# A change to a kernel

A Trainium2 kernel in raw Bass. Each change is traced through the code before it is run; then its result is given, and at the end why.

## The inputs

From the reference program:

~~~python
kernel_name = 'mk_flamingo_gated_d2_seqx_r8_6de8d7'
~~~

The reference program's inputs, by name, type and shape:

~~~text
x: float32 [16, 128, 256]
ctx_2048: float32 [16, 128, 256]
mask_Bx1x2048_fk1: float32 [16, 1, 256]
g_xattn: float32 [2]
g_ffn: float32 [2]
L0_xattn_time_decay: float32 [256]
L0_xattn_time_first: float32 [256]
L0_ffn_gate_w: float32 [704, 256]
L0_ffn_up_w: float32 [704, 256]
L0_ffn_down_w: float32 [256, 704]
L0_ffn_gate_s: float32 [704]
L0_ffn_up_s: float32 [704]
L0_ffn_down_s: float32 [256]
L1_xattn_Wq: float32 [128, 128]
L1_xattn_bq: float32 [128]
L1_xattn_Wk: float32 [128, 128]
L1_xattn_bk: float32 [128]
L1_xattn_Wv: float32 [128, 128]
L1_xattn_bv: float32 [128]
L1_ffn_Wg: float32 [256, 8]
L1_ffn_W1: float32 [8, 256, 352]
L1_ffn_W3: float32 [8, 256, 352]
L1_ffn_W2: float32 [8, 352, 256]
L1_ffn_sw1: float32 [256, 352]
L1_ffn_sw3: float32 [256, 352]
L1_ffn_sw2: float32 [352, 256]
~~~

## The kernel

This version passes the check below. Parts that the changes do not touch are left out, as marked.

~~~python
from contextlib import ExitStack
import concourse.bass as bass
from concourse import mybir
fp32 = mybir.dt.float32
bf16 = mybir.dt.bfloat16
u32 = mybir.dt.uint32
ALU = mybir.AluOpType
ACT = mybir.ActivationFunctionType
AX = mybir.AxisListType
P = 128
B, C = 16, 256
NG, GB = 4, 4
# ... lines 13 to 15 left out
HEADS, HD = 16, 8
T = 256
NE, EH = 8, 352
NH = -(-EH // P)
CAP = B * P // NE
SLOTS = NE * CAP
NEG = 1000000.0
EPS = 1e-5
STACK = 60
def width(i, n):
    return min(P, n - i * P)
class Chain:
    def __init__(self, eng, sem, start=0):
        self.eng, self.sem, self.start, self.n = eng, sem, start, 0
    def do(self, ins):
        ins.then_inc(self.sem, 1)
        self.n += 1
        return self.n
    def wait(self, n=None):
# ... lines 35 to 44 stand in the diff
    ct = ctx.rearrange("b p c -> p b c")
    ot = out.rearrange("b p c -> p b c")
    with ExitStack() as keep:
# ... lines 48 to 55 left out
        tg = sb("tg", [P, 4])
# ... lines 57 to 70 left out
        maskT = sb("maskT", [P, 2, B])
        zeros = sb("zeros", [P, 2 * (C + 1)])
# ... lines 73 to 92 left out
        s_alone = {e: sem(f"s_alone_{e}") for e in ("sp", "dve", "pe", "pool")}
        def alone(eng):
            eng.sem_inc(s_alone[{nc.sync: "sp", nc.vector: "dve", nc.tensor: "pe", nc.gpsimd: "pool"}[eng]], 1)
# ... lines 96 to 114 left out
        def power_step(eng, n, s_var, s_rstd, nth):
            eng.wait_ge(s_var, nth)
            eng.tensor_tensor(rstd[:, 0:n], veps[:, 0:n], neghalf[:, 0:n], ALU.pow).then_inc(s_rstd, 1)
# ... lines 118 to 147 left out
        with ExitStack() as part:
            wkv = part.enter_context(ExitStack())
            def sbp(name, shape, dt=fp32):
                return sb(name, shape, dt, part)
            def sbw(name, shape, dt=fp32):
                return sb(name, shape, dt, wkv)
            def semp(name):
                return sem(name, part)
# ... lines 156 to 171 left out
            upos = sbw("upos", [P, 2])
            uneg = sbw("uneg", [P, 2])
            steps01 = sbw("steps01", [P, GB, P])
            DEC = sbw("DEC", [P, 2, GT])
# ... lines 176 to 182 stand in the diff
            PA = sbw("PA", [P, 2, GB, P])
            PB = sbw("PB", [P, 2, GB, P])
            SA = sbw("SA", [P, 2, GT])
            SB = sbw("SB", [P, 2, GT])
# ... lines 187 to 343 left out
            def dve_h(dve, ch, g, i):
# ... lines 345 to 348 left out
                dve.scalar_tensor_tensor(out=HP[0:m, i, :], in0=H1[0:m, i % 2, :], scalar=hgu[0:m, i:i + 1],
                                         in1=bank[2 * (i % 2) + 1][0:m, :], op0=ALU.mult,
                                         op1=ALU.mult).then_inc(s_h, 1)
# ... lines 352 to 365 left out
            def dve_x2(dve, g, DB, ks=(0, 1)):
                for k in ks:
                    dve.wait_ge(s_dn, 1 + 2 * g + k + 1)
# ... lines 369 to 375 stand in the diff
                    for primed_sem in at_one:
                        sp.sem_inc(primed_sem, 1)
                    def load_x(g):
                        sp.dma_start(X[:, bass.ds(GB * g, GB), :], xt[:, bass.ds(GB * g, GB), :]).then_inc(s_x, 16)
                    def load_ctx(g):
                        sp.dma_start(CV[:, :, :], ct[:, bass.ds(GB * g, GB), :]).then_inc(s_c, 16)
# ... lines 382 to 392 left out
                    with nc.allow_non_contiguous_dma(reason="small vectors"):
# ... lines 394 to 396 left out
                        for dst, src in small:
                            sp.dma_start(dst, src).then_inc(s_ld, 16)
# ... lines 399 to 404 left out
                    for dst, src in ((wk[:], wkT), (wv[:], wvT),
# ... lines 406 to 410 left out
                        sp.dma_start(dst, src).then_inc(s_late, 16)
                    with sp.Fori(1, NG) as g:
                        sp.wait_ge(s_vT, 1 + 2 * g)
# ... lines 414 to 425 stand in the diff
                    dz = dispatched[0:SLOTS, :].rearrange("(p a b) c -> a p (b c)", p=P, b=2)
                    for a in range(N_ZERO):
                        sp.dma_start(dz[a], zeros[:, :]).then_inc(s_zero, 16)
                    cz = combined[1:, :].rearrange("(p a b) c -> a p (b c)", p=P, b=2)
                    for a in range(N_ZERO):
                        sp.dma_start(cz[a], zeros[:, 0:2 * C]).then_inc(s_zero, 16)
                    sp.wait_ge(s_mst, 16 * N_ROWS)
                    sp.wait_ge(s_zero, 2 * 16 * N_ZERO)
                @block.scalar
                def _(act):
                    act.wait_ge(s_ld, 16 * N_SMALL)
                    act.activation(tg[:], gates[:], ACT.Tanh).then_inc(s_act0, 1)
# ... lines 438 to 504 left out
                def _(dve):
# ... lines 506 to 552 left out
                    before = ch.n
# ... lines 554 to 569 left out
                    dve.wait_ge(s_x2, 1 + 2 * (NG - 1))
            wkv.close()
            with ExitStack() as att:
                def sbp(name, shape, dt=fp32):
                    return sb(name, shape, dt, att)
# ... lines 575 to 582 stand in the diff
                Z3 = sbp("Z3", [P, T])
                QK = sbp("QK", [P, 2 * T])
                PARTS = sbp("PARTS", [P, 6, T], bf16)
                VF = sbp("VF", [P, 2, P])
                MX = sbp("MX", [P, 2, HEADS, 2])
                NM = sbp("NM", [2 * HEADS, P])
                NP = sbp("NP", [2 * HEADS, 3, P], bf16)
# ... lines 590 to 597 stand in the diff
                a_dve = semp("a_dve")
                a_pool = semp("a_pool")
                a_var = semp("a_var")
                a_rstd = semp("a_rstd")
                a_z3 = semp("a_z3")
                a_proj = semp("a_proj")
                a_qk = semp("a_qk")
# ... lines 605 to 607 left out
                a_scr = semp("a_scr")
                a_mscr = semp("a_mscr")
                a_vps = semp("a_vps")
                a_vf = semp("a_vf")
                a_vp = semp("a_vp")
                a_s = semp("a_s")
                a_red = semp("a_red")
                a_mxT = semp("a_mxT")
                a_nm = semp("a_nm")
                a_np = semp("a_np")
                a_st = semp("a_st")
                a_exp = semp("a_exp")
                a_pv = semp("a_pv")
                a_av = semp("a_av")
                a_yT = semp("a_yT")
# ... lines 623 to 634 stand in the diff
                    return g + (k + ahead) // GB, (k + ahead) % GB
                def later(count):
                    return not isinstance(count, int) or count > 0
                def pe_proj_k(pe, g, k):
                    pe.wait_ge(a_cx[k], 32 * (g + 1))
                    pe.matmul(MISC[:, T:2 * T], wk[:], CX[:, k, :], start=True, stop=True)
                def pe_proj_q(pe, g, k):
                    pe.wait_ge(a_z3, GB * g + k + 1)
                    pe.matmul(MISC[:, 0:T], wq[:], Z3[:], start=True, stop=True).then_inc(a_proj, 1)
                def pe_v(pe, k):
                    for st in range(2):
# ... lines 646 to 677 stand in the diff
                        pe.wait_ge(a_vp, b + 1)
                        if later(b):
                            pe.wait_ge(a_av, b)
                    grp = 0 if i < 3 else 1
                    pe.wait_ge(a_exp, 8 * b + 2 * i + st + 1)
# ... lines 683 to 687 left out
                def pe_yT(pe, b):
                    pe.wait_ge(a_av, b + 1)
                    for tt in range(2):
                        for grp in range(2):
                            last = pe.transpose(MISC[:, (2 * tt + grp) * P:(2 * tt + grp + 1) * P],
                                                AV[:, grp, tt * P:(tt + 1) * P], ident[:])
                    last.then_inc(a_yT, 1)
# ... lines 695 to 699 left out
                def dve_stats(dve, ch, b, step):
# ... lines 701 to 706 left out
                    else:
                        ch.wait()
                        dve.tensor_scalar(veps[:, 0:1], mv[:, 0:1, 1], EPS, None, ALU.add).then_inc(a_var, 1)
                LN_COUNT = lambda b: 1 if isinstance(b, int) and b < GB else b - 2
                def dve_z3(dve, b):
                    n = b if isinstance(b, int) and b < GB else 0
                    dve.wait_ge(a_rstd, LN_COUNT(b))
                    if later(b):
                        dve.wait_ge(a_proj, b)
                    dve.tensor_scalar(Z3[:], xb(b), mv[:, n, 0:1], rstd[:, n:n + 1], ALU.subtract, ALU.mult).then_inc(a_z3, 1)
                def dve_vf(dve, b):
                    dve.wait_ge(a_vps, b + 1)
                    if later(b):
# ... lines 720 to 731 stand in the diff
                    dve.wait_ge(a_yT, b + 1)
                    den_a = yt[:, :, 0, :].rearrange("p t (j r) -> p t j r", j=4)[:, :, :, 0:27]\
                        .rearrange("p t j (i r) -> p t j i r", r=9)[:, :, :, :, 8]
                    den_b = yt[:, :, 1, :].rearrange("p t (j r) -> p t j r", j=4)[:, :, :, 8]
                    ch.do(dve.reciprocal(RD[:, :, :, 3], den_b))
                    for tt in range(2):
# ... lines 738 to 746 stand in the diff
                        dst = YA[:, tt, :].rearrange("p (j i d) -> p j i d", j=4, i=4)
                        src = yt[:, tt, 0, :].rearrange("p (j r) -> p j r", j=4)[:, :, 0:27]\
                            .rearrange("p j (i r) -> p j i r", r=9)[:, :, :, 0:8]
                        ch.do(dve.tensor_tensor(dst[:, :, 0:3, :], src,
                                                RD[:, tt, :, 0:3].unsqueeze(3).broadcast_to([P, 4, 3, 8]), ALU.mult))
                    dst = YA[:, :, :].rearrange("p t (j i d) -> p t j i d", j=4, i=4)[:, :, :, 3, :]
                    src = yt[:, :, 1, :].rearrange("p t (j r) -> p t j r", j=4)[:, :, :, 0:8]
                    dve.tensor_tensor(dst, src, RD[:, :, :, 3].unsqueeze(3).broadcast_to([P, 2, 4, 8]), ALU.mult)\
                        .then_inc(a_ya, 1)
                def dve_x3(dve, b):
                    dve.wait_ge(a_yo, b + 1)
                    dve.tensor_tensor(xb(b), xb(b), MISC[:, 0:T], ALU.add).then_inc(a_x3, 1)
# ... lines 759 to 761 left out
                def act_qk(act, b):
                    act.wait_ge(a_proj, b + 1)
                    if later(b):
                        act.wait_ge(a_rest, 2 * b)
                    for c in range(2):
                        act.activation(QK[:, c * T:(c + 1) * T], MISC[:, c * T:(c + 1) * T], ACT.Identity,
                                       bias=bqk[:, c:c + 1]).then_inc(a_qk, 1)
                def act_part(act, b, r):
# ... lines 770 to 776 stand in the diff
                def act_nm(act, b):
                    act.wait_ge(a_mxT, b + 1)
                    if later(b):
                        act.wait_ge(a_np, b)
                    act.activation(NM[:], MISC[0:2 * HEADS, 0:P], ACT.Copy, scale=-1.0).then_inc(a_nm, 1)
                def act_exp(act, g, k, i, st):
                    n = 8 * (GB * g + k) + 2 * i + st
                    act.wait_ge(a_st, n + 1)
                    if later(n - 3):
                        act.wait_ge(a_pv, n - 3)
                    act.activation(PT[:, i % 2, st, :, :].rearrange("p j t -> p (j t)"), TBK[st], ACT.Exp)\
                        .then_inc(a_exp, 1)
# ... lines 789 to 791 left out
                def pool_masked(pool, g, k):
                    pool.wait_ge(a_qk, 2 * (GB * g + k) + 2)
                    pool.wait_ge(a_cx[k], 32 * (g + 1))
                    pool.tensor_tensor(QK2, QK2, MB[:, k, :].unsqueeze(1).broadcast_to([P, 2, T]), ALU.mult).then_inc(a_masked, 1)
                def pool_rest(pool, b, r):
                    pool.wait_ge(a_part, 2 * b + r + 1)
                    pool.tensor_tensor(QK2 if r == 0 else part_of(2), QK2, part_of(r), ALU.subtract).then_inc(a_rest, 1)
                def pool_vp(pool, g, k):
# ... lines 800 to 803 left out
                    for st in range(2):
                        for i in range(4):
                            lo = 9 * i if i < 3 else 0
                            dst = VP[:, k, st, :, :].rearrange("p (j i) c -> p j i c", i=4)[:, :, i, lo:lo + 8]
                            src = VF[:, st, :].rearrange("p (j i d) -> p j i d", j=4, i=4)[:, :, i, :]
# ... lines 809 to 811 left out
                def pool_np(pool, pch, b):
                    pool.wait_ge(a_nm, b + 1)
                    if later(b):
                        pool.wait_ge(a_mscr, 16 * b)
                    nil = zeros[0:2 * HEADS, 0:P]
                    for r in range(2):
                        if r > 0:
                            pch.wait()
                        pch.do(pool.tensor_tensor(NP[:, r, :], NM[:], nil, ALU.add))
                        pch.wait()
                        last = pool.tensor_tensor(NM[:] if r == 0 else NP[:, 2, :], NM[:], NP[:, r, :], ALU.subtract)
                        if r == 0:
# ... lines 824 to 859 stand in the diff
                    alone(sp)
                    sp.dma_start(max_scr[k % 2].rearrange("r p c -> p r c"), NP[:, :, :]).then_inc(a_mscr, 16)
# ... lines 862 to 930 stand in the diff
                        act_qk(act, 0)
                        act_part(act, 0, 0)
                        for i in range(NI):
                            act_tanh(act, G3, i)
                            if i == 0:
                                act_part(act, 0, 1)
                            elif i > 1:
                                act_part(act, i // 2, i % 2)
                            if i in (1, 3):
# ... lines 940 to 945 stand in the diff
                            if p == 1 and there(b, -1):
# ... lines 947 to 963 stand in the diff
                            pool_rest(pool, b, 0)
                            pool_rest(pool, b, 1)
                            if b == 0:
                                pch.do(pool.memset(VP[:, :, :, :, :], 0.0))
                                pch.wait()
                                for i in range(4):
                                    c = 9 * i + 8 if i < 3 else 8
                                    pch.do(pool.memset(VP[:, :, :, :, :].rearrange("p s a (j i) c -> p (s a) j i c", i=4)[:, :, :, i, c],
# ... lines 972 to 997 stand in the diff
                            if b > 0:
                                pe.wait_ge(a_vf, b)
                            pe_proj_k(pe, 0, b)
                            pe_proj_q(pe, 0, b)
                        def values(b):
                            pe.wait_ge(a_qk, 2 * b + 2)
                            pe_v(pe, b)
# ... lines 1005 to 1012 stand in the diff
                                pe_mxT(pe, 0, 0)
                            if (b, p) == (1, 3):
                                pe.wait_ge(a_nm, 1)
                                pe_proj_k(pe, 0, AHEAD_V)
                                pe_proj_q(pe, 0, AHEAD_V)
                        pe_z2T(pe, G3)
                        for i in range(NI):
# ... lines 1020 to 1029 left out
                            elif i > 0:
                                project(i // 2)
                        for t in range(GB):
# ... lines 1033 to 1081 stand in the diff
                        ln4 = Chain(dve, m_ln)
# ... lines 1083 to 1096 stand in the diff
                            dve_h1(dve, fch, G3, i)
                            dve_h(dve, fch, G3, i)
                            if i % 2 == 1:
                                dve_vf(dve, i // 2)
                            elif i > 0:
                                dve_z3(dve, i // 2 + 1)
                        reduces(0, 4, 16)
                        dve_x2(dve, G3, DB, (0,))
# ... lines 1105 to 1133 stand in the diff
                            if tail(b, p) in range(LN4 + 1, LN4 + 1 + G3):
# ... lines 1135 to 1143 stand in the diff
            def semp(name):
                return sem(name, part)
# ... lines 1146 to 1217 left out
            with nc.Block() as block:
# ... lines 1219 to 1450 left out
                def _(dve):
# ... lines 1452 to 1526 left out
                    before = ch.n
# ... lines 1528 to 1587 left out
~~~

## The check

Each version is built for the chip and then run in the instruction-level simulator with its race detector on. The run must end, and the outputs must be finite and agree with the reference within bounds. A version can fail by a data race, a semaphore race, a deadlock, NaN or inf, wrong values, a read of memory that it has not written, or a refusal by the build. The simulator fills memory that was never written with NaN and refuses most reads of bytes that still belong to an earlier tile.

## Change 1, to the kernel above

~~~diff
--- before.py
+++ after.py
@@ -35,10 +35,8 @@
         self.eng.wait_ge(self.sem, self.start + (self.n if n is None else n))
 def flamingo_kernel(nc, x, ctx, mask, g_xattn, g_ffn, time_decay, time_first, gate_wT, up_wT, down_wT,
                     gate_s, up_s, down_s, wqT, bq, wkT, bk, wvT, bv, Wg, W1, W3, W2, sw1, sw3, sw2, out):
-    stack_scr = nc.dram_tensor("stack_scr", [2, 6, P, T], bf16).ap()
+    stack_scr = nc.dram_tensor("stack_scr", [B, 2, STACK * HEADS, T], bf16).ap()
     max_scr = nc.dram_tensor("max_scr", [2, 3, 2 * HEADS, P], bf16).ap()
-    qrow_scr = nc.dram_tensor("qrow_scr", [B, 12, T], bf16).ap()
-    krow_scr = nc.dram_tensor("krow_scr", [B, 12, T], bf16).ap()
     dispatched = nc.dram_tensor("dispatched", [SLOTS + B * P, C + 1], fp32).ap()
     combined = nc.dram_tensor("combined", [1 + B * P, C], fp32).ap()
     xt = x.rearrange("b p c -> p b c")
@@ -176,7 +174,7 @@
             mrow = sbw("mrow", [B, T])
             mtmp = sbw("mtmp", [B, 3, T])
             mparts = sbw("mparts", [B, 3, 3, T], bf16)
-            onesb = sbw("onesb", [6, T], bf16)
+            onesb = sbw("onesb", [B, T], bf16)
             Z1 = sbw("Z1", [P, GB, C])
             EA = sbw("EA", [P, 2, GB, P])
             EB = sbw("EB", [P, 2, GB, P])
@@ -369,7 +367,7 @@
                     xs = X[:, bass.ds(GB * g + 2 * k, 2), :].rearrange("p b c -> p (b c)")
                     dve.scalar_tensor_tensor(out=xs, in0=DB[k][:, :], scalar=tg[:, 2:3], in1=xs,
                                              op0=ALU.mult, op1=ALU.add).then_inc(s_x2, 1)
-            N_SMALL, N_ROWS, N_ZERO = 13, 9, SLOTS // P // 2
+            N_SMALL, N_ROWS, N_ZERO = 13, 14, SLOTS // P // 2
             with nc.Block() as block:
                 @block.sync
                 def _(sp):
@@ -414,12 +412,20 @@
                         load_x(g)
                         load_ctx(g)
                     sp.wait_ge(s_mp, 1)
-                    every = lambda part, n: mparts[:, part[0], part[1], :].unsqueeze(1).broadcast_to([B, n, T])
-                    rows = [(qrow_scr[:, 0:3, :], every((0, 0), 3)), (qrow_scr[:, 3:5, :], every((0, 1), 2)),
-                            (qrow_scr[:, 5:6, :], every((0, 2), 1)), (qrow_scr[:, 6:9, :], mparts[:, 1, :, :]),
-                            (qrow_scr[:, 9:12, :].rearrange("b r t -> b (r t)"), zeros[0:B, 0:3 * T // 2].bitcast(bf16)),
-                            (krow_scr[:, 0:3, :], mparts[:, 2, :, :]), (krow_scr[:, 3:5, :], mparts[:, 2, 0:2, :]),
-                            (krow_scr[:, 5:6, :], every((2, 0), 1)), (krow_scr[0, 6:12, :], onesb[:])]
+                    def mask_rows(side, lo, hi):
+                        return stack_scr[:, side, (48 + lo) * HEADS:(48 + hi) * HEADS, :]
+                    def same(row, n):
+                        return row.unsqueeze(1).broadcast_to([B, n * HEADS, T])
+                    def each(part, r):
+                        return same(mparts[:, part, r, :], 1)
+                    nil = zeros[0:B, 0:T // 2].bitcast(bf16)
+                    rows = [(mask_rows(0, 0, 3), same(mparts[:, 0, 0, :], 3)), (mask_rows(0, 3, 5), same(mparts[:, 0, 1, :], 2)),
+                            (mask_rows(0, 5, 6), each(0, 2)),
+                            (mask_rows(0, 6, 7), each(1, 0)), (mask_rows(0, 7, 8), each(1, 1)), (mask_rows(0, 8, 9), each(1, 2)),
+                            (mask_rows(0, 9, 12), same(nil, 3)),
+                            (mask_rows(1, 0, 1), each(2, 0)), (mask_rows(1, 1, 2), each(2, 1)), (mask_rows(1, 2, 3), each(2, 2)),
+                            (mask_rows(1, 3, 4), each(2, 0)), (mask_rows(1, 4, 5), each(2, 1)),
+                            (mask_rows(1, 5, 6), each(2, 0)), (mask_rows(1, 6, 12), same(onesb[:, :], 6))]
                     assert len(rows) == N_ROWS
                     for dst, src in rows:
                         sp.dma_start(dst, src).then_inc(s_mst, 16)
@@ -575,8 +581,8 @@
                 def semp(name):
                     return sem(name, att)
                 NS = GB
-                QA = sbp("QA", [P, NS, HEADS, T], bf16)
-                KA = sbp("KA", [P, NS, HEADS, T], bf16)
+                HALF = HEADS // 2
+                QKA = sbp("QKA", [P, NS, 2, HALF, T], bf16)
                 VP = sbp("VP", [P, NS, 2, HEADS, 32])
                 CX = sbp("CX", [P, NS, T])
                 MB = sbp("MB", [P, NS, T])
@@ -590,8 +596,7 @@
                 AV = sbp("AV", [P, 2, T])
                 RD = sbp("RD", [P, 2, 4, 4])
                 YA = sbp("YA", [P, 2, P])
-                a_zero = [semp(f"a_zero{k}") for k in range(NS)]
-                a_ones = [semp(f"a_ones{k}") for k in range(NS)]
+                maskG = sbp("maskG", [P, 2, B])
                 a_cx = [semp(f"a_cx{k}") for k in range(NS)]
                 a_qa = [semp(f"a_qa{k}") for k in range(NS)]
                 a_mx = [semp(f"a_mx{k}") for k in range(NS)]
@@ -623,12 +628,12 @@
                 a_ya = semp("a_ya")
                 a_yo = semp("a_yo")
                 a_x3 = semp("a_x3")
+                a_mg = semp("a_mg")
                 SBK = [bank[0], bank[1]]
                 TBK = [psum[:, 2 * 512:4 * 512], psum[:, 4 * 512:6 * 512]]
                 PVB, MISC = bank[6], bank[7]
                 PT = HP[:, :, :].rearrange("p (a s q) (r t) -> p a s (q r) t", a=2, s=2, r=2)
                 AHEAD_S, AHEAD_V, AHEAD_Q = 2, 3, 4
-                TURN = 6
                 def xb(b):
                     return X[:, bass.ds(b, 1), :].rearrange("p b c -> p (b c)")
                 def at(g, k, ahead):
@@ -646,32 +651,61 @@
                         last = pe.matmul(MISC[:, st * P:(st + 1) * P], CX[:, k, st * P:(st + 1) * P], wv[:],
                                          start=True, stop=True)
                     last.then_inc(a_vps, 1)
+                def rows_of(h):
+                    lo = 64 * (h // HALF)
+                    return slice(lo, lo + STACK), h % HALF
+                def head_of(n):
+                    return n // 2 + HALF * (n % 2)
+                def score(pe, k, n, tt, SBK):
+                    rows, h = rows_of(head_of(n))
+                    return pe.matmul(SBK[n % 2][:, tt * T:(tt + 1) * T], QKA[rows, k, 0, h, tt * P:(tt + 1) * P],
+                                     QKA[rows, k, 1, h, :], start=True, stop=True)
+                def score_T(pe, k, i, st, j):
+                    rows, h = rows_of(4 * j + i)
+                    return pe.matmul(TBK[st][:, j * T:(j + 1) * T], QKA[rows, k, 1, h, st * P:(st + 1) * P],
+                                     QKA[rows, k, 0, h, :], start=True, stop=True)
+                def score_bank(pe, g, k, n):
+                    b = GB * g + k
+                    if n == 0:
+                        pe.wait_ge(a_qa[k], 32 * (g + 1))
+                    if later(HEADS * b + n - 1):
+                        pe.wait_ge(a_red, HEADS * b + n - 1)
+                def turned_bank(pe, g, k, i, st):
+                    n = 8 * (GB * g + k) + 2 * i + st
+                    if i == 0 and st == 0:
+                        pe.wait_ge(a_mx[k], 32 * (g + 1))
+                    if later(n - 1):
+                        pe.wait_ge(a_exp, n - 1)
                 def pe_scores(pe, g, k, p, SBK=SBK):
-                    b = GB * g + k
-                    if p == 0:
-                        pe.wait_ge(a_qa[k], 16 * N_FILL * (g + 1))
-                    for h in (2 * p, 2 * p + 1):
-                        if later(HEADS * b + h - 1):
-                            pe.wait_ge(a_red, HEADS * b + h - 1)
-                        for tt in range(2):
-                            last = pe.matmul(SBK[h % 2][:, tt * T:(tt + 1) * T], QA[:, k, h, tt * P:(tt + 1) * P],
-                                             KA[:, k, h, :], start=True, stop=True)
-                        last.then_inc(a_s, 1)
+                    score_bank(pe, g, k, 2 * p)
+                    score_bank(pe, g, k, 2 * p + 1)
+                    for tt in range(2):
+                        for n in (2 * p, 2 * p + 1):
+                            last = score(pe, k, n, tt, SBK)
+                            if tt == 1:
+                                last.then_inc(a_s, 1)
+                def pe_scoresT(pe, g, k, i, st):
+                    turned_bank(pe, g, k, i, st)
+                    for j in (0, 2, 1, 3):
+                        last = score_T(pe, k, i, st, j)
+                    last.then_inc(a_st, 1)
+                def pe_both(pe, to_score, to_turn, p):
+                    i, st = p // 2, p % 2
+                    score_bank(pe, *to_score, 2 * p)
+                    score(pe, to_score[1], 2 * p, 0, SBK)
+                    turned_bank(pe, *to_turn, i, st)
+                    score_T(pe, to_turn[1], i, st, 2)
+                    score(pe, to_score[1], 2 * p, 1, SBK).then_inc(a_s, 1)
+                    score_T(pe, to_turn[1], i, st, 3)
+                    score_bank(pe, *to_score, 2 * p + 1)
+                    score(pe, to_score[1], 2 * p + 1, 0, SBK)
+                    score_T(pe, to_turn[1], i, st, 0)
+                    score(pe, to_score[1], 2 * p + 1, 1, SBK).then_inc(a_s, 1)
+                    score_T(pe, to_turn[1], i, st, 1).then_inc(a_st, 1)
                 def pe_mxT(pe, g, k):
                     pe.wait_ge(a_red, HEADS * (GB * g + k + 1))
                     pe.transpose(MISC[0:2 * HEADS, 0:P], MX[:, k % 2, :, :].rearrange("p h t -> p (h t)"),
                                  ident[:]).then_inc(a_mxT, 1)
-                def pe_scoresT(pe, g, k, i, st):
-                    n = 8 * (GB * g + k) + 2 * i + st
-                    if i == 0 and st == 0:
-                        pe.wait_ge(a_mx[k], 16 * (g + 1))
-                    if later(n - 1):
-                        pe.wait_ge(a_exp, n - 1)
-                    for j in range(4):
-                        h = 4 * j + i
-                        last = pe.matmul(TBK[st][:, j * T:(j + 1) * T],
-                                         KA[:, k, h, st * P:(st + 1) * P], QA[:, k, h, :], start=True, stop=True)
-                    last.then_inc(a_st, 1)
                 def pe_pv(pe, g, k, i, st):
                     b = GB * g + k
                     if i == 0 and st == 0:
@@ -720,12 +754,12 @@
                         dve.wait_ge(a_vp, b)
                     dve.tensor_tensor(VF[:, :, :], MISC[:, 0:T].rearrange("p (s c) -> p s c", s=2),
                                       bvb[:, :].unsqueeze(1).broadcast_to([P, 2, P]), ALU.add).then_inc(a_vf, 1)
-                def dve_reduce(dve, g, k, h, SBK=SBK):
+                def dve_reduce(dve, g, k, n, SBK=SBK):
                     b, par = GB * g + k, k % 2
-                    if h == 0 and later(b - 1):
+                    if n == 0 and later(b - 1):
                         dve.wait_ge(a_mxT, b - 1)
-                    dve.wait_ge(a_s, HEADS * b + h + 1)
-                    dve.tensor_reduce(MX[:, par, h, :], SBK[h % 2][:, :].rearrange("p (a s) -> p a s", a=2),
+                    dve.wait_ge(a_s, HEADS * b + n + 1)
+                    dve.tensor_reduce(MX[:, par, head_of(n), :], SBK[n % 2][:, :].rearrange("p (a s) -> p a s", a=2),
                                       axis=AX.X, op=ALU.max).then_inc(a_red, 1)
                 yt = MISC[:, :].rearrange("p (t g c) -> p t g c", t=2, g=2)
                 def dve_sums(dve, ch, b):
@@ -738,9 +772,8 @@
                         ch.do(dve.reciprocal(RD[:, tt, :, 0:3], den_a[:, tt]))
                 def dve_factors(dve, ch, b):
                     ch.wait()
-                    for tt in range(2):
-                        rd = RD[:, tt, :, :].rearrange("p j i -> p (j i)")
-                        ch.do(dve.tensor_scalar(rd, rd, maskT[:, tt, bass.ds(b, 1)], tg[:, 1:2], ALU.mult, ALU.mult))
+                    rd = RD[:, :, :, :].rearrange("p t j i -> p t (j i)")
+                    ch.do(dve.tensor_tensor(rd, rd, maskG[:, :, bass.ds(b, 1)].broadcast_to([P, 2, HEADS]), ALU.mult))
                 def dve_y(dve, ch, b):
                     ch.wait()
                     for tt in range(2):
@@ -770,7 +803,7 @@
                     if r == 0:
                         act.wait_ge(a_masked, b + 1)
                         if later(b):
-                            act.wait_ge(a_scr, 16 * b)
+                            act.wait_ge(a_scr, 16 * N_STORE * b)
                     else:
                         act.wait_ge(a_rest, 2 * b + 1)
                     act.activation(part_of(r), QK2, ACT.Copy).then_inc(a_part, 1)
@@ -824,36 +857,31 @@
                             pch.do(last)
                     last.then_inc(a_np, 1)
                 NP_STEPS = 3
-                N_FILL = 8
+                N_STORE = 6
                 def sp_ctx(sp, g, k):
                     sp.dma_start(CX[:, k, :], ctx[bass.ds(GB * g + k, 1), :, :].rearrange("b p c -> (b p) c")).then_inc(a_cx[k], 16)
                     sp.dma_start(MB[:, k, :], mask[bass.ds(GB * g + k, 1), :].broadcast_to([P, T])).then_inc(a_cx[k], 16)
-                def sp_rows(sp, g, k):
-                    b = GB * g + k
-                    if later(b - 2):
-                        sp.wait_ge(a_s, HEADS * (b - 1) + 1)
-                        alone(sp)
-                    rows = lambda scr_, n: scr_[bass.ds(b, 1), 0:n, :].rearrange("b r t -> (b r) t").unsqueeze(1)\
-                        .broadcast_to([n, HEADS, T])
-                    sp.dma_start(QA[48:60, k, :, :], rows(qrow_scr, 12)).then_inc(a_qa[k], 16)
-                    sp.dma_start(KA[48:54, k, :, :], rows(krow_scr, 6)).then_inc(a_qa[k], 16)
                 def sp_store(sp, g, k):
                     b = GB * g + k
                     sp.wait_ge(a_rest, 2 * b + 2)
                     alone(sp)
-                    if later(b - 1):
-                        gg, kk = at(g, k, -2)
-                        sp.wait_ge(a_qa[kk], 16 * N_FILL * (gg + 1))
-                    sp.dma_start(stack_scr[k % 2].rearrange("r c t -> c r t"), PARTS[:, :, :]).then_inc(a_scr, 16)
+                    to = stack_scr[bass.ds(b, 1), :, 0:6 * P, :].rearrange("o q (r c) t -> (o c) q r t", c=P)
+                    for side, block, parts in ((0, 0, (0, 3)), (1, 0, (3, 6)), (0, 3, (0, 2)), (1, 3, (4, 6)),
+                                               (0, 5, (0, 1)), (1, 5, (5, 6))):
+                        lo, hi = parts
+                        dst, src = to[:, side, block:block + hi - lo, :], PARTS[:, lo:hi, :]
+                        sp.dma_start(dst, src).then_inc(a_scr, 16)
                 def sp_fill(sp, g, k):
-                    sp.wait_ge(a_scr, 16 * (GB * g + k + 1))
+                    b = GB * g + k
+                    sp.wait_ge(a_scr, 16 * N_STORE * (b + 1))
                     alone(sp)
-                    scr = stack_scr[k % 2]
-                    for dst, parts, row in ((QA, (0, 3), 0), (KA, (3, 6), 0), (QA, (0, 2), 24), (KA, (4, 6), 24),
-                                            (QA, (0, 1), 40), (KA, (5, 6), 40)):
-                        lo, hi = parts
-                        sp.dma_start(dst[row:row + HD * (hi - lo), k, :, :],
-                                     scr[lo:hi, :, :].rearrange("r (d h) t -> (r d) h t", d=HD)).then_inc(a_qa[k], 16)
+                    if later(b - 3):
+                        sp.wait_ge(a_s, HEADS * (b - 1) + 1)
+                        alone(sp)
+                    scr = stack_scr[bass.ds(b, 1), :, :, :].rearrange("o q (r f h) t -> f (o r) q (h t)", f=2, h=HALF)
+                    for half in range(2):
+                        sp.dma_start(QKA[64 * half:64 * half + STACK, k, :, :, :].rearrange("p q h t -> p q (h t)"),
+                                     scr[half]).then_inc(a_qa[k], 16)
                 def sp_max_store(sp, g, k):
                     b = GB * g + k
                     sp.wait_ge(a_np, b + 1)
@@ -862,69 +890,72 @@
                 def sp_max_fill(sp, g, k):
                     sp.wait_ge(a_mscr, 16 * (GB * g + k + 1))
                     alone(sp)
-                    sp.dma_start(QA[57:60, k, :, :], max_scr[k % 2].rearrange("r (h t) c -> r h (t c)", t=2))\
-                      .then_inc(a_mx[k], 16)
+                    for half in range(2):
+                        lo = 64 * half + STACK - 3
+                        sp.dma_start(QKA[lo:lo + 3, k, 0, :, :],
+                                     max_scr[k % 2, :, HEADS * half:HEADS * (half + 1), :].rearrange("r (h t) c -> r h (t c)", t=2))\
+                          .then_inc(a_mx[k], 16)
                 def tail(b, p):
                     return 8 * (b - (B - 2)) + p if isinstance(b, int) and b >= B - 2 else None
                 def there(b, ahead=0):
                     return not isinstance(b, int) or 0 <= b + ahead < B
-                def turns(eng, slot, start, group):
-                    for p in range(TURN):
-                        slot(start, 0, 0, p)
-                    def turn(ch, g, k):
-                        for p in range(TURN, 8):
-                            slot(ch, g, k, p)
-                        for p in range(TURN):
-                            slot(ch, *at(g, k, 1), p)
-                    with eng.Fori(0, NG - 1) as g:
-                        ch = group(g)
+                def turns(eng, slot, ch, sem_, per_batch):
+                    for k in range(GB):
+                        for p in range(8):
+                            slot(ch, 0, k, p)
+                    after = ch.n if ch else 0
+                    group = lambda g: Chain(eng, sem_, after + per_batch * GB * (g - 1)) if ch else None
+                    with eng.Fori(1, NG - 1) as g:
+                        ch_g = group(g)
                         for k in range(GB):
-                            turn(ch, g, k)
-                    ch = group(NG - 1)
+                            for p in range(8):
+                                slot(ch_g, g, k, p)
+                    ch_g = group(NG - 1)
                     for k in range(GB):
-                        turn(ch, NG - 1, k)
+                        for p in range(8):
+                            slot(ch_g, NG - 1, k, p)
+                    for p in range(8):
+                        slot(ch_g, NG, 0, p)
                 PRO = [bank[4], bank[5]]
                 DB = [bank[2], bank[3]]
                 G3 = NG - 1
                 LN4, TURN4 = 3, 9
-                def zero(eng, stacked, k):
-                    eng.memset(stacked[:, k, :, :].rearrange("p h t -> p (h t)").bitcast(fp32), 0.0).then_inc(a_zero[k], 1)
                 with nc.Block() as block:
                     @block.sync
                     def _(sp):
                         for k in range(GB):
                             sp_ctx(sp, 0, k)
                         for b in range(AHEAD_V):
-                            sp.wait_ge(a_zero[b], 2)
-                            sp.dma_start(KA[54:60, b, :, :], krow_scr[0, 6:12, :].unsqueeze(1).broadcast_to([6, HEADS, T]))\
-                              .then_inc(a_ones[b], 16)
-                            sp_rows(sp, 0, b)
                             sp_store(sp, 0, b)
                             sp_fill(sp, 0, b)
-                        sp.wait_ge(a_zero[GB - 1], 2)
-                        sp.dma_start(KA[54:60, GB - 1, :, :], krow_scr[0, 6:12, :].unsqueeze(1).broadcast_to([6, HEADS, T]))\
-                          .then_inc(a_ones[GB - 1], 16)
+                            if b == 0:
+                                sp.wait_ge(a_vps, 1)
+                                alone(sp)
+                                sp_ctx(sp, 1, 0)
                         sp_max_store(sp, 0, 0)
                         sp_max_fill(sp, 0, 0)
-                        def sp_batch(g, k, last):
-                            if not last:
-                                sp.wait_ge(a_vps, GB * g + k + 1)
+                        sp_store(sp, 0, AHEAD_V)
+                        def sp_batch(g, k):
+                            b = GB * g + k
+                            if there(b, 3):
+                                sp_fill(sp, *at(g, k, 3))
+                            if there(b, 1):
+                                sp_max_store(sp, *at(g, k, 1))
+                            if there(b, 5):
+                                sp.wait_ge(a_vps, b + 2)
                                 alone(sp)
-                                sp_ctx(sp, g + 1, k)
-                            if not last or k + AHEAD_V < GB:
-                                sp_rows(sp, *at(g, k, AHEAD_V))
-                                sp_store(sp, *at(g, k, AHEAD_V))
-                            if not last or k + 1 < GB:
-                                sp_max_store(sp, *at(g, k, 1))
-                            if not last or k + AHEAD_V < GB:
-                                sp_fill(sp, *at(g, k, AHEAD_V))
-                            if not last or k + 1 < GB:
+                                sp_ctx(sp, *at(g, k, 5))
+                            if there(b, 1):
                                 sp_max_fill(sp, *at(g, k, 1))
-                        with sp.Fori(0, NG - 1) as g:
-                            for k in range(GB):
-                                sp_batch(g, k, False)
-                        for k in range(GB):
-                            sp_batch(NG - 1, k, True)
+                            if there(b, 4):
+                                sp_store(sp, *at(g, k, 4))
+                        for b in range(3):
+                            sp_batch(0, b)
+                        with sp.Fori(0, NG - 2) as g:
+                            for k in range(3, 3 + GB):
+                                sp_batch(*at(g, 0, k))
+                        for b in range(GB * (NG - 2) + 3, B):
+                            sp_batch(*divmod(b, GB))
                     @block.scalar
                     def _(act):
                         act_zt(act, G3)
@@ -940,6 +971,8 @@
                                 act_qk(act, i // 2 + 1)
                         act_nm(act, 0)
                         act_qk(act, AHEAD_V)
+                        act_part(act, AHEAD_V, 0)
+                        act_part(act, AHEAD_V, 1)
                         act.wait_ge(s_dn, 1 + 2 * NG)
                         def slot(_, g, k, p):
                             b = GB * g + k
@@ -947,17 +980,16 @@
                                 act_av(act, b - 1)
                             if there(b):
                                 act_exp(act, g, k, p // 2, p % 2)
-                            if p < 2 and there(b, AHEAD_V):
-                                act_part(act, b + AHEAD_V, p)
-                            if p == 7 and there(b, AHEAD_Q):
-                                act_qk(act, b + AHEAD_Q)
                             if p == 0 and there(b, 1):
                                 act_nm(act, b + 1)
-                        turns(act, slot, None, lambda g: None)
+                            if p == 2 and there(b, AHEAD_Q):
+                                act_qk(act, b + AHEAD_Q)
+                            if p in (3, 5) and there(b, AHEAD_Q):
+                                act_part(act, b + AHEAD_Q, p // 2 - 1)
+                        turns(act, slot, None, None, 0)
                     @block.gpsimd
                     def _(pool):
                         pch = Chain(pool, a_pool)
-                        zero(pool, QA, 0)
                         power_step(pool, GB, a_var, a_rstd, 1)
                         for b in range(AHEAD_V):
                             pool_masked(pool, 0, b)
@@ -972,26 +1004,25 @@
                                                        1.0))
                                 pch.wait()
                             pool_vp(pool, 0, b)
-                            zero(pool, QA, b + 1)
-                        zero(pool, KA, GB - 1)
                         pool_np(pool, pch, 0)
                         pool_masked(pool, 0, AHEAD_V)
-                        before = pch.n
+                        pool_rest(pool, AHEAD_V, 0)
+                        pool_rest(pool, AHEAD_V, 1)
                         def slot(pch, g, k, p):
                             b = GB * g + k
                             if tail(b, p) in range(LN4, LN4 + G3):
                                 pool_power4(pool, tail(b, p) - LN4)
-                            if p < 2 and there(b, AHEAD_V):
-                                pool_rest(pool, b + AHEAD_V, p)
+                            if p == 0 and there(b, AHEAD_Q):
+                                power_step(pool, 1, a_var, a_rstd, LN_COUNT(b + AHEAD_Q))
                             if p == 1 and there(b, 1):
                                 pool_np(pool, pch, b + 1)
-                            if p == 7 and there(b, AHEAD_Q):
+                            if p == 2 and there(b, AHEAD_Q):
                                 pool_masked(pool, *at(g, k, AHEAD_Q))
-                            if p == 6 and there(b, AHEAD_Q):
-                                power_step(pool, 1, a_var, a_rstd, LN_COUNT(b + AHEAD_Q))
-                            if p == 6 and there(b, AHEAD_V):
+                            if p in (3, 5) and there(b, AHEAD_Q):
+                                pool_rest(pool, b + AHEAD_Q, p // 2 - 1)
+                            if p == 7 and there(b, AHEAD_V):
                                 pool_vp(pool, *at(g, k, AHEAD_V))
-                        turns(pool, slot, pch, lambda g: Chain(pool, a_pool, before + NP_STEPS * (1 + GB * g)))
+                        turns(pool, slot, pch, a_pool, NP_STEPS)
                     @block.tensor
                     def _(pe):
                         def project(b):
@@ -1005,8 +1036,6 @@
                         pairs = [(b, p) for b in range(2) for p in range(8)]
                         def pair():
                             b, p = pairs.pop(0)
-                            if p == 0:
-                                pe.wait_ge(a_ones[b], 16)
                             pe_scores(pe, 0, b, p, PRO)
                             if (b, p) == (1, 0):
                                 pe.wait_ge(a_vf, AHEAD_V)
@@ -1033,49 +1062,53 @@
                             pe_down(pe, G3, t, DB, pair)
                         while pairs:
                             pair()
-                        pe.wait_ge(a_ones[2], 16)
-                        pe.wait_ge(a_ones[3], 16)
                         pe.wait_ge(s_x2, 1 + 2 * NG)
                         pe.wait_ge(a_red, 2 * HEADS)
                         def slot(_, g, k, p):
                             b = GB * g + k
                             i, st = p // 2, p % 2
-                            if there(b, AHEAD_S):
-                                pe_scores(pe, *at(g, k, AHEAD_S), p)
-                            if p == 2 and there(b, -1):
-                                if there(b, 1):
-                                    pe.wait_ge(a_nm, b + 2)
-                                else:
-                                    pe.wait_ge(a_x3, b - 1)
-                                pe_yT(pe, b - 1)
                             if p == 1 and there(b, -1):
                                 pe_pv(pe, *at(g, k, -1), 3, st)
-                            if there(b):
+                            if there(b, AHEAD_S):
+                                pe_both(pe, at(g, k, AHEAD_S), (g, k), p)
+                            elif there(b):
                                 pe_scoresT(pe, g, k, i, st)
-                            if p == 7 and there(b, AHEAD_Q):
-                                pe_proj_q(pe, *at(g, k, AHEAD_Q))
                             if i > 0 and there(b):
                                 pe_pv(pe, g, k, i - 1, st)
                             elif p == 0 and there(b, -1):
                                 pe_pv(pe, *at(g, k, -1), 3, st)
                             if p == 0 and there(b, 1):
-                                if there(b, AHEAD_V):
-                                    pe.wait_ge(a_qk, 2 * (b + AHEAD_V) + 2)
+                                if there(b, 2):
+                                    if not isinstance(b, int) or b > 0:
+                                        pe.wait_ge(a_vf, b + 3)
+                                    else:
+                                        pe.wait_ge(a_qk, 2 * AHEAD_V + 2)
+                                else:
+                                    pe.wait_ge(a_x3, b - 1)
                                 pe_mxT(pe, *at(g, k, 1))
-                            if p == 4 and there(b, -1):
+                            if p == 1 and there(b, AHEAD_Q):
+                                pe.wait_ge(a_nm, b + 2)
+                                pe_proj_k(pe, *at(g, k, AHEAD_Q))
+                                pe_proj_q(pe, *at(g, k, AHEAD_Q))
+                            if p == 3 and there(b, -1):
+                                if there(b, AHEAD_Q):
+                                    pe.wait_ge(a_qk, 2 * (b + AHEAD_Q) + 2)
+                                elif there(b, 1):
+                                    pe.wait_ge(a_nm, b + 2)
+                                else:
+                                    pe.wait_ge(a_x3, b - 1)
+                                pe_yT(pe, b - 1)
+                            if p == 5 and there(b, -1):
                                 pe_yo(pe, b - 1)
                             if tail(b, p) in range(TURN4, TURN4 + 2 * G3):
                                 pe_turn4(pe, *divmod(tail(b, p) - TURN4, 2), SBK[(tail(b, p) - TURN4) % 2])
-                            if p == 6 and there(b, AHEAD_Q):
-                                pe.wait_ge(a_vf, b + AHEAD_V + 1)
-                                pe_proj_k(pe, *at(g, k, AHEAD_Q))
-                            if p == 5 and there(b, AHEAD_V):
+                            if p == 6 and there(b, AHEAD_V):
                                 if there(b, -1):
                                     pe.wait_ge(a_x3, b)
                                 else:
-                                    pe.wait_ge(a_nm, 2)
+                                    pe.wait_ge(a_qk, 2 * AHEAD_Q + 2)
                                 pe_v(pe, at(g, k, AHEAD_V)[1])
-                        turns(pe, slot, None, lambda g: None)
+                        turns(pe, slot, None, None, 0)
                     @block.vector
                     def _(dve):
                         fch = Chain(dve, s_dvech, after_wkv[0])
@@ -1083,14 +1116,12 @@
                         ch = Chain(dve, a_dve)
                         last_of = layer_norm_stats(ch, xt_tile(0), GB)
                         last_of.then_inc(a_var, 1)
+                        dve.tensor_scalar(maskG[:, :, :], maskT[:, :, :], tg[:, 1:2], None, ALU.mult).then_inc(a_mg, 1)
                         dve_z3(dve, 0)
-                        zero(dve, KA, 0)
-                        zero(dve, KA, 1)
                         def reduces(b, lo, hi):
                             for h in range(lo, hi):
                                 dve_reduce(dve, 0, b, h, PRO)
                         dve_z3(dve, 1)
-                        zero(dve, KA, 2)
                         for i in range(NI):
                             if i == NI - 1:
                                 reduces(0, 0, 4)
@@ -1105,29 +1136,30 @@
                         reduces(1, 0, 12)
                         dve_x2(dve, G3, DB, (1,))
                         reduces(1, 12, 16)
-                        before = ch.n
-                        per_batch = 2 + 3 + 2 + 2
+                        dve.wait_ge(a_mg, 1)
                         def slot(ch, g, k, p):
                             b = GB * g + k
-                            if p == 6 and there(b, AHEAD_Q):
+                            if p == 0 and there(b, AHEAD_Q):
                                 dve_stats(dve, ch, b + AHEAD_Q, 0)
-                            if p == 7 and there(b, AHEAD_Q):
-                                dve_z3(dve, b + AHEAD_Q)
                             if there(b, AHEAD_S):
                                 dve_reduce(dve, *at(g, k, AHEAD_S), 2 * p)
-                            if p == 6 and there(b, AHEAD_Q):
+                            if p == 0 and there(b, AHEAD_Q):
                                 dve_stats(dve, ch, b + AHEAD_Q, 1)
-                            if p == 3 and there(b, -1):
+                            if p == 1 and there(b, AHEAD_Q):
+                                dve_z3(dve, b + AHEAD_Q)
+                            if p == 4 and there(b, -1):
                                 dve_factors(dve, ch, b - 1)
+                            if p == 7 and there(b, AHEAD_V):
+                                dve_vf(dve, b + AHEAD_V)
                             if there(b, AHEAD_S):
                                 dve_reduce(dve, *at(g, k, AHEAD_S), 2 * p + 1)
-                            if p == 6 and there(b, AHEAD_Q):
+                            if p == 0 and there(b, AHEAD_Q):
                                 dve_stats(dve, ch, b + AHEAD_Q, 2)
-                            if p == 2 and there(b, -1):
+                            if p == 3 and there(b, -1):
                                 dve_sums(dve, ch, b - 1)
-                            if p == 3 and there(b, -1):
+                            if p == 4 and there(b, -1):
                                 dve_y(dve, ch, b - 1)
-                            if p == 4 and there(b, -1):
+                            if p == 5 and there(b, -1):
                                 dve_x3(dve, b - 1)
                             if tail(b, p) in range(LN4, LN4 + G3):
                                 dve_statistics(ln4, tail(b, p) - LN4)
@@ -1135,9 +1167,7 @@
                                 dve_normalise(dve, tail(b, p) - LN4 - 1)
                             if tail(b, p) in range(TURN4, TURN4 + 2 * G3):
                                 dve_turn4(dve, *divmod(tail(b, p) - TURN4, 2), SBK[(tail(b, p) - TURN4) % 2])
-                            if p == 5 and there(b, AHEAD_V):
-                                dve_vf(dve, b + AHEAD_V)
-                        turns(dve, slot, ch, lambda g: Chain(dve, a_dve, before + per_batch * GB * g))
+                        turns(dve, slot, ch, a_dve, 2 + 3 + 1 + 2)
         with ExitStack() as part:
             def sbp(name, shape, dt=fp32):
                 return sb(name, shape, dt, part)
~~~

### Trace

1. Hunks in order.
- Scratch: `stack_scr` becomes [16, 2, 960, 256]; `qrow_scr` and `krow_scr` go.
- `onesb` becomes [16, T]; N_ROWS goes from 9 to 14; the mask rows go straight into `stack_scr`.
- `QA`/`KA` become `QKA` [P, 4, 2, 8, 256]; `maskG` and `a_mg` are new; `a_zero`, `a_ones`, `TURN` go.
- PE scores are split over partitions 0-59 and 64-123, with `pe_both` interleaving scores and turned scores.
- `dve_reduce` uses `head_of(n)`; `dve_factors` uses `maskG`.
- SP stores, fills and max fills; `turns` and its chain bases; slot positions on all five queues.

2. Scratch layout. The store sees `(r c)` with c=128, so row = 128·block + c, and c = 16d + h as in the old `(d h)`. That is 16·(8·block + d) + h. The fill reads `(r f h)` as 16r + 8f + h, so r = 8·block + d. Blocks 0..5 give r 0..47; `mask_rows` starts at 48·16 = 768 and ends at 960. Blocks (0,3,5) match old rows (0,24,40) with the same part ranges.

3. Mask rows. Side 0: (0,0)x3, (0,1)x2, (0,2), then part 1 rows 0..2, then zeros for 9..11. Side 1: part 2 rows 0,1,2,0,1,0, then six ones rows. Both equal the old lists. Shapes: `same(row, n)` is [16, 16n, 256], as the destination is; `nil` is 128 fp32 = 256 bf16. There are 14 entries, and `s_mst` is awaited at 16·N_ROWS before the block ends. The memset of `onesb` is in left-out lines.

4. Is any part of `QKA` read unwritten? Each half's fill writes 60 partitions, both sides, 8·256 columns; PE reads `slice(lo, lo + STACK)`. Partitions 60-63 and 124-127 are never read, so removing the zero memsets leaves no hole. The tile takes 32768 B, against 65536 B for the old pair.

5. The size-1 `o` is grouped with a non-adjacent dim in `(o c)` and `(o r)`. The stride is well defined because o has one element; what the builder does with it is not printed, so no fault can rest on it.

6. Row tiles. The Trainium skill's PSUM page says writes from different row tiles into one bank and quadrant collide. `head_of(n)`: even n gives heads 0..7 (partitions 0-59) in SBK[0]; odd n gives heads 8..15 (64-123) in SBK[1]. For `score_T`, head 4j+i: j=0,1 is the lower half in columns 0..511 of TBK, j=2,3 the upper half in columns 512..1023. Among the scores and turned scores every bank therefore sees one row tile, in `pe_both` too. A 60-partition operand starting at 64 stays inside rows 64-127.

7. Bank reuse. `score_bank` for n waits for a_red ≥ 16b+n-1, so the reduce of n-2 is complete; `turned_bank` waits for exp n-2. In `pe_scores` both waits now come first: the second needs reduces through 2p-1, which come from earlier pairs. In `pe_both` the wait for 2p+1 needs the reduce of 2p-1 only. No cycle appears. `a_s` increments in order n, n+1.

8. Fill WAR. `sp_fill` of batch 4 rewrites slot 0, last read by batch 0's turned scores in PE slot 0. It waits for a_s ≥ 16·3+1, the first score of batch 3, issued in slot 1; matmuls complete in program order. Batch 3 is the first use of slot 3, so `later(0)` skipping is right. For batch b+3 in `sp_batch(b)`, the wait is met in PE slot b at p=0, before slot b+1 needs `a_qa`.

9. Max fill. Rows 57-59 and 121-123 are rewritten after reduce, mxT, nm, np and store, hence after that batch's scores. `HEADS * half` selects 16 rows = 8 heads × 2 turns. Could `max_scr[k % 2]` be overwritten before the fill two batches back is done? The chain a_np, a_nm, a_mxT runs through PE after it waited for that batch's `a_mx`. It closes even for b = 13, 14, where no fill is issued. The counts 32(g+1) match two DMAs.

10. Stores. Six DMAs give 96 per batch. `act_part` waits for 96b and fill for 96(b+1). When fill b+3 waits, store b+4 has not been issued, so only the intended increments can meet it. `act_part(3, 0)` in the prologue needs stores 0..2, all issued before `sp_max_store(sp, 0, 0)`.

11. Context. `sp_ctx` for b+5 goes into slot (b+1)%4 after a_vps ≥ b+2, so v(b+1) has read CX. Does MB's reader also precede it? SP had already waited for a_rest of batch b+1 in its store, which follows `pool_masked`. The prologue ctx(4) comes after store 0 and v(0). v(0) needs no later SP work in the printed lines; lines 1020-1029 are left out.

12. MISC, slot b: mxT waits for vf(b+2), or qk(3) at b=0; proj waits for nm(b+1); yT waits for qk(b+4); yo follows y's reads through YA; v waits for x3(b-1), or qk(4) at b=0. Last trips: b=13 mxT needs a_vf 16, v(15) in slot 12; b=14 needs a_x3 13, batch 12 in slot 13; b=12..14 yT falls to a_nm; b=15 needs a_x3 14 and b=16 needs 15. Each names the bank's previous reader.

13. Deadlock run in slot b. DVE p=0 ends with var; Pool p=0 makes rstd; DVE p=1 does reduce 2, then z3(b+4) with a_proj ≥ b+4 already met. PE p=1 issues `pe_both` before proj_q waits. ACT p=2 qk needs rest(b+3) from slot b-1, or the prologue's rest(3). Pool p=2 masked, ACT p=3 part, Pool p=3 rest, ACT and Pool p=5 second round, SP store. At p=6 PE issues v, and at p=7 DVE reduces 14 then vf. Context b+4 came in `sp_batch(b-1)`. Nothing points backward.

14. Loop bases. DVE per slot is 2 stats + 3 sums + 1 factors + 2 y = 8, matching `2 + 3 + 1 + 2`; slots 4..11 all do the whole set. `after` is taken after group 0, and groups 1 and 2 start at after and after+32, the last at after+64. Pool does 3 each. SP's loop covers b = 3..10, with b+5 ≤ 15; b = 11..15 are static.

15. `maskG`: DVE writes it, then waits for a_mg ≥ 1 before the slots, so the factors are ordered. [P, 2, 1] broadcast to [P, 2, 16] matches rd, and mask × gate × reciprocal equals the old product up to rounding order. RD is complete after the three reciprocals.

16. Weighing: no traced line leads to a race, cycle, hole or wrong row. The riskiest access is the fill's overwrite of a `QKA` slot, closed by `sp.wait_ge(a_s, HEADS * (b - 1) + 1)`; next is MISC, closed by step 12's waits. What remains is unseen lines and the builder's view of `(o c)`. The forecast is a pass.

Verdict before the run: it passes the check (chance of passing: 77 in 100).

### Result

The version passed the check. It also gave the right result on a Trainium2 chip.

## Why change 1 passed

A near version failed with a data race:

~~~text
RaceCondition: Single-core race (core 0)
WRITE(QKA) without proper synchronization with prior op READ(QKA) which is PE instruction #488, but this WRITE is only synchronized with PE instructions through #464. The current op is SDMA packets on HWDGE queue of SP (qSPDynamicHW) engines 0,1,2,3,4,5,6,7,8,9,10,11,12,13,14 (#119 on engine 0).
Prior Instruction I-2787 :  PE Matmult out=[dt.float32@psum_set+2048:[[4096, 128], [1, 256]]] in=[dt.bfloat16@QKA_set+768:[[16384, 60], [1, 256]], dt.bfloat16@QKA_set+2944:[[16384, 60], [1, 128]]] start_tensor_calc=True stop_tensor_calc=True tile_size=(64, 128) tile_position=(0, 0) 
[cut]
~~~

From that version to this one:

~~~diff
--- before.py
+++ after.py
@@ -876,5 +876,5 @@
                     sp.wait_ge(a_scr, 16 * N_STORE * (b + 1))
                     alone(sp)
-                    if later(b - 4):
+                    if later(b - 3):
                         sp.wait_ge(a_s, HEADS * (b - 1) + 1)
                         alone(sp)
~~~

The easiest place to break is the reuse of a `QKA` slot: `sp_fill` of batch b overwrites slot b % 4, which batch b-4's turned scores still read. `sp_fill` guards this with `if later(b - 3):` and `sp.wait_ge(a_s, HEADS * (b - 1) + 1)`. The code's `later` is true for an integer only when `count > 0`. At b=3 it gives 0 and skips, which is sound, as slot 3 has had no reader. At b=4 it gives 1, so SP waits for a_s ≥ 49, batch 3's first score bank. PE issues that in slot 1, after all of slot 0, and the Trainium skill says matmuls complete in program order.

The near version had `if later(b - 4):`, which also skips b=4, the first reuse. Its message fits. Row 16384 makes offset 768 slot 0, side 0, h=3, and 2944 is slot 0, side 1, h=3, column 128. With output element 2048, `TBK[1]`, this is batch 0's turned score i=3, st=1, j=0, issued at p=7 of slot 0.

SP's latest remaining wait before fill 4 is for store 4, which follows a_rest ≥ 10. ACT's second part of batch 4 comes at p=5, after its exp of p=5 has waited for a_st ≥ 6, so SP is ordered only after the turned score of p=5, likely the "#464" of the message, and not after that of p=7.

The trace in hindsight. Step 8 decided it: it found the wait, the skipped `later(0)` and the pair of batches 4 and 0 that the near version raced on. Step 12's "yo follows y's reads through YA" rests on the wait in `pe_yo`, whose lines are left out; `a_ya` is printed where it is created and incremented, but no wait on it is. Step 14's two chained steps of `dve_stats` are likewise mostly left out. The result settles step 5's doubt: the builder accepts `(o c)` and `(o r)` with the size-1 `o`. It also bears out steps 6 and 7, with no bank conflict between row tiles reported and a right result on the chip.

To carry over. When a fill into one of N slots skips its reuse wait for the first batches, evaluate the guard at batch N, the first reuse, and check that the skip ends at batch N-1 at the latest.
